# Per-gather completion semaphores in a ring, and pacing of the later embedding gathers on the Pool queue

A Trainium2 kernel in raw Bass, reviewed for correctness before it was run.

## The reference

~~~python
import numpy as np
import jax
import jax.numpy as jnp
def _softmax(x, axis=-1):
    return jax.nn.softmax(x, axis=axis)
def _gelu(x):
    return jax.nn.gelu(x, approximate=True)
def _silu(x):
    return jax.nn.silu(x)
def _sigmoid(x):
    return jax.nn.sigmoid(x)
def _layernorm(x, axis=-1, eps=1e-05):
    m = jnp.mean(x, axis=axis, keepdims=True)
    v = jnp.var(x, axis=axis, keepdims=True)
    return (x - m) / jnp.sqrt(v + eps)
def _scatter_add(tgt, idx, src, axis=0):
    return tgt.at[idx].add(src)
def _segment_sum(src, seg, n):
    return jax.ops.segment_sum(src, seg, n)
kernel_name = 'mk_dlrm_tower_d1_rec_r8_5bc315'
def setup_inputs(seed: int=0):
    np.random.seed(seed)
    _w = jnp.asarray
    def _rec_inputs():
        import jax
        import jax.numpy as jnp
        _tk = jax.random.key(seed)
        ids = jnp.stack([jax.random.randint(jax.random.fold_in(_tk, 200 + f), (512,), 0, v, jnp.int32) for f, v in enumerate([12500, 1000, 1250, 12500, 125000, 1250, 12500, 12500, 1250, 1000, 1000, 1000, 1250, 1250, 1250, 1000, 1250, 12500, 1250, 1250, 1250, 1000, 1000, 1250, 1250, 1000])], axis=1)
        tbl_0 = 0.05 * jax.random.normal(jax.random.fold_in(_tk, 500 + 0), (12500, 128), jnp.float32)
        tbl_1 = 0.05 * jax.random.normal(jax.random.fold_in(_tk, 500 + 1), (1000, 128), jnp.float32)
        tbl_2 = 0.05 * jax.random.normal(jax.random.fold_in(_tk, 500 + 2), (1250, 128), jnp.float32)
        tbl_3 = 0.05 * jax.random.normal(jax.random.fold_in(_tk, 500 + 3), (12500, 128), jnp.float32)
        tbl_4 = 0.05 * jax.random.normal(jax.random.fold_in(_tk, 500 + 4), (125000, 128), jnp.float32)
        tbl_5 = 0.05 * jax.random.normal(jax.random.fold_in(_tk, 500 + 5), (1250, 128), jnp.float32)
        tbl_6 = 0.05 * jax.random.normal(jax.random.fold_in(_tk, 500 + 6), (12500, 128), jnp.float32)
        tbl_7 = 0.05 * jax.random.normal(jax.random.fold_in(_tk, 500 + 7), (12500, 128), jnp.float32)
        tbl_8 = 0.05 * jax.random.normal(jax.random.fold_in(_tk, 500 + 8), (1250, 128), jnp.float32)
        tbl_9 = 0.05 * jax.random.normal(jax.random.fold_in(_tk, 500 + 9), (1000, 128), jnp.float32)
        tbl_10 = 0.05 * jax.random.normal(jax.random.fold_in(_tk, 500 + 10), (1000, 128), jnp.float32)
        tbl_11 = 0.05 * jax.random.normal(jax.random.fold_in(_tk, 500 + 11), (1000, 128), jnp.float32)
        tbl_12 = 0.05 * jax.random.normal(jax.random.fold_in(_tk, 500 + 12), (1250, 128), jnp.float32)
        tbl_13 = 0.05 * jax.random.normal(jax.random.fold_in(_tk, 500 + 13), (1250, 128), jnp.float32)
        tbl_14 = 0.05 * jax.random.normal(jax.random.fold_in(_tk, 500 + 14), (1250, 128), jnp.float32)
        tbl_15 = 0.05 * jax.random.normal(jax.random.fold_in(_tk, 500 + 15), (1000, 128), jnp.float32)
        tbl_16 = 0.05 * jax.random.normal(jax.random.fold_in(_tk, 500 + 16), (1250, 128), jnp.float32)
        tbl_17 = 0.05 * jax.random.normal(jax.random.fold_in(_tk, 500 + 17), (12500, 128), jnp.float32)
        tbl_18 = 0.05 * jax.random.normal(jax.random.fold_in(_tk, 500 + 18), (1250, 128), jnp.float32)
        tbl_19 = 0.05 * jax.random.normal(jax.random.fold_in(_tk, 500 + 19), (1250, 128), jnp.float32)
        tbl_20 = 0.05 * jax.random.normal(jax.random.fold_in(_tk, 500 + 20), (1250, 128), jnp.float32)
        tbl_21 = 0.05 * jax.random.normal(jax.random.fold_in(_tk, 500 + 21), (1000, 128), jnp.float32)
        tbl_22 = 0.05 * jax.random.normal(jax.random.fold_in(_tk, 500 + 22), (1000, 128), jnp.float32)
        tbl_23 = 0.05 * jax.random.normal(jax.random.fold_in(_tk, 500 + 23), (1250, 128), jnp.float32)
        tbl_24 = 0.05 * jax.random.normal(jax.random.fold_in(_tk, 500 + 24), (1250, 128), jnp.float32)
        tbl_25 = 0.05 * jax.random.normal(jax.random.fold_in(_tk, 500 + 25), (1000, 128), jnp.float32)
        _rk = jax.random.fold_in(_tk, 7)
        r_dense_features = -0.000520686 + 1.00062 * jax.random.normal(jax.random.fold_in(_rk, 101), (512, 128), jnp.float32)
        W_top1 = 0.0405887 * jax.random.normal(jax.random.fold_in(_tk, 801), (607, 512), jnp.float32)
        W_top2 = 0.0441942 * jax.random.normal(jax.random.fold_in(_tk, 802), (512, 256), jnp.float32)
        W_top3 = 0.0625 * jax.random.normal(jax.random.fold_in(_tk, 803), (256, 1), jnp.float32)
        b_top1 = jnp.zeros((512,), jnp.float32)
        b_top2 = jnp.zeros((256,), jnp.float32)
        return (r_dense_features, ids, tbl_0, tbl_1, tbl_2, tbl_3, tbl_4, tbl_5, tbl_6, tbl_7, tbl_8, tbl_9, tbl_10, tbl_11, tbl_12, tbl_13, tbl_14, tbl_15, tbl_16, tbl_17, tbl_18, tbl_19, tbl_20, tbl_21, tbl_22, tbl_23, tbl_24, tbl_25, W_top1, b_top1, W_top2, b_top2, W_top3)
    r_dense_features, ids, tbl_0, tbl_1, tbl_2, tbl_3, tbl_4, tbl_5, tbl_6, tbl_7, tbl_8, tbl_9, tbl_10, tbl_11, tbl_12, tbl_13, tbl_14, tbl_15, tbl_16, tbl_17, tbl_18, tbl_19, tbl_20, tbl_21, tbl_22, tbl_23, tbl_24, tbl_25, W_top1, b_top1, W_top2, b_top2, W_top3 = _rec_inputs()
    def _L0_rec_setup():
        import jax, jax.numpy as jnp
        import numpy as np
        NUM_SPARSE = 26
        EMBED_DIM = 128
        BATCH = 2048
        key = jax.random.key(seed)
        k1, k2 = jax.random.split(key)
        dense_features = jax.random.normal(k1, (BATCH, EMBED_DIM), dtype=jnp.float32)
        sparse_features = jax.random.normal(k2, (BATCH, NUM_SPARSE, EMBED_DIM), dtype=jnp.float32)
        return {'dense_features': dense_features, 'sparse_features': sparse_features}
    _L0_rec_all = _L0_rec_setup()
    _L0_rec_in = {k: v for k, v in _L0_rec_all.items() if k in ()}
    del _L0_rec_all
    return {'r_dense_features': r_dense_features, 'ids': ids, 'tbl_0': tbl_0, 'tbl_1': tbl_1, 'tbl_2': tbl_2, 'tbl_3': tbl_3, 'tbl_4': tbl_4, 'tbl_5': tbl_5, 'tbl_6': tbl_6, 'tbl_7': tbl_7, 'tbl_8': tbl_8, 'tbl_9': tbl_9, 'tbl_10': tbl_10, 'tbl_11': tbl_11, 'tbl_12': tbl_12, 'tbl_13': tbl_13, 'tbl_14': tbl_14, 'tbl_15': tbl_15, 'tbl_16': tbl_16, 'tbl_17': tbl_17, 'tbl_18': tbl_18, 'tbl_19': tbl_19, 'tbl_20': tbl_20, 'tbl_21': tbl_21, 'tbl_22': tbl_22, 'tbl_23': tbl_23, 'tbl_24': tbl_24, 'tbl_25': tbl_25, 'W_top1': W_top1, 'b_top1': b_top1, 'W_top2': W_top2, 'b_top2': b_top2, 'W_top3': W_top3}
def reference(r_dense_features, ids, tbl_0, tbl_1, tbl_2, tbl_3, tbl_4, tbl_5, tbl_6, tbl_7, tbl_8, tbl_9, tbl_10, tbl_11, tbl_12, tbl_13, tbl_14, tbl_15, tbl_16, tbl_17, tbl_18, tbl_19, tbl_20, tbl_21, tbl_22, tbl_23, tbl_24, tbl_25, W_top1, b_top1, W_top2, b_top2, W_top3):
    import jax
    import jax.numpy as jnp
    def _L0_rec_ref(dense_features, sparse_features):
        import jax, jax.numpy as jnp
        import numpy as np
        NUM_SPARSE = 26
        EMBED_DIM = 128
        BATCH = 2048
        F = NUM_SPARSE + 1
        combined = jnp.concatenate([dense_features[:, None, :], sparse_features], axis=1)
        interactions = jnp.einsum('bfd,bgd->bfg', combined, combined)
        iu, ju = jnp.triu_indices(F, k=1)
        interactions_flat = interactions[:, iu, ju]
        return jnp.concatenate([dense_features, interactions_flat], axis=1)
    e = jnp.stack([tbl_0[ids[:, 0]], tbl_1[ids[:, 1]], tbl_2[ids[:, 2]], tbl_3[ids[:, 3]], tbl_4[ids[:, 4]], tbl_5[ids[:, 5]], tbl_6[ids[:, 6]], tbl_7[ids[:, 7]], tbl_8[ids[:, 8]], tbl_9[ids[:, 9]], tbl_10[ids[:, 10]], tbl_11[ids[:, 11]], tbl_12[ids[:, 12]], tbl_13[ids[:, 13]], tbl_14[ids[:, 14]], tbl_15[ids[:, 15]], tbl_16[ids[:, 16]], tbl_17[ids[:, 17]], tbl_18[ids[:, 18]], tbl_19[ids[:, 19]], tbl_20[ids[:, 20]], tbl_21[ids[:, 21]], tbl_22[ids[:, 22]], tbl_23[ids[:, 23]], tbl_24[ids[:, 24]], tbl_25[ids[:, 25]]], axis=1)
    z = _L0_rec_ref(r_dense_features, e)
    z = z.reshape(z.shape[0], -1)
    h = jnp.concatenate([z, r_dense_features], axis=1)
    h = jnp.maximum(h @ W_top1 + b_top1, 0.0)
    h = jnp.maximum(h @ W_top2 + b_top2, 0.0)
    y = h @ W_top3
    return y
_drawn_inputs = setup_inputs
def setup_inputs(seed=0):
    import zlib
    import numpy as np
    out = dict(_drawn_inputs(seed))
    spreads = {'b_top1': (0.0, 0.1), 'b_top2': (0.0, 0.1)}
    factors = {}
    for name, (base, spread) in spreads.items():
        noise = np.random.default_rng([zlib.crc32(name.encode()), seed]).standard_normal(out[name].shape)
        drawn = base * np.exp(spread * noise) if base else spread * noise
        out[name] = jnp.asarray(drawn.astype(out[name].dtype))
    for name, factor in factors.items():
        out[name] = (out[name] * factor).astype(out[name].dtype)
    return out
~~~

## The kernel before

This version passed the check below.

~~~python
import concourse.bass as bass
from concourse import mybir
from contextlib import ExitStack
F32 = mybir.dt.float32
F32R = mybir.dt.float32r
I32 = mybir.dt.int32
ACT = mybir.ActivationFunctionType
ALU = mybir.AluOpType
P = 128
B = 512
TILES = B // P
ROWS = [12500, 1000, 1250, 12500, 125000, 1250, 12500, 12500, 1250, 1000, 1000, 1000, 1250,
        1250, 1250, 1000, 1250, 12500, 1250, 1250, 1250, 1000, 1000, 1250, 1250, 1000]
NTAB = len(ROWS)
NF = NTAB + 1
SLOTS = 32
ONE_HOT = [1, 9, 10, 11, 2, 15, 5, 21, 22, 25]
GATHERED = [f for f in range(NTAB) if f not in ONE_HOT]
KP = P
CHUNKS = [-(-ROWS[f] // P) for f in ONE_HOT]
MAXC = max(CHUNKS)
CHUNK0 = [sum(CHUNKS[:i]) for i in range(len(ONE_HOT) + 1)]
NOH, NG = len(ONE_HOT), len(GATHERED)
SLOT_FEATURE = [0] + [f + 1 for f in GATHERED] + [f + 1 for f in ONE_HOT]
GROUPS_AHEAD = 5
UNIT = 32
NCK = B // UNIT
PER_GATHER = P // UNIT
GROUP = NG // PER_GATHER
assert GROUP * PER_GATHER == NG and NG * UNIT == B
NG_COL = NF
QUADS = P // 32
Q = P // QUADS
CHUNK_Q = 8
NCH = Q // CHUNK_Q
FLAT_W = NF - 1
FLAT = NF * FLAT_W
BAND = 14
BAND_ROWS = NF
NBAND = BAND_ROWS * BAND
KT, KR = 3, 9 * BAND
ONE_AT = NBAND - BAND
assert KT * KR == NBAND and BAND_ROWS * NF - BAND < FLAT + BAND
def band_pair(n):
    if n >= ONE_AT:
        return (NF - 1, n - ONE_AT - 1) if n > ONE_AT else None
    row, e = divmod(n, BAND)
    return divmod(NF * (row + 1) - BAND + e, FLAT_W)
HALVES, HB = 2, B // 2
H1, H2 = 512, 256
N1, N2 = H1 // P, H2 // P
K1 = KT + 1
OH_RING, IDS_RING = 8, 4
WARM_UP = 9
def pair_rows_of_w1():
    rows, seen = [], set()
    for k in range(KT):
        for pair in [band_pair(n) for n in range(k * KR, (k + 1) * KR)] + [None] * (P - KR):
            row = None
            if pair and pair[0] != pair[1]:
                i, j = sorted(SLOT_FEATURE[s] for s in pair)
                if (i, j) not in seen:
                    seen.add((i, j))
                    row = P + i * NF - i * (i + 1) // 2 + (j - i - 1)
            rows.append(row)
    assert len(seen) == NF * (NF - 1) // 2
    return rows
BIAS_ROW = ONE_AT // KR * P + ONE_AT % KR
ACT_CHUNK = [(i, c) for i in range(NOH) for c in ((4, 8) if CHUNKS[i] > 8 else (5,))]
DVE_CHUNK = [(i, c) for i in range(NOH) for c in range(CHUNKS[i]) if (i, c) not in ACT_CHUNK]
def chunks_made(chunks, i):
    return len([k for k in chunks if k[0] <= i])
PIECES = [[(0, 4), (4, CHUNKS[0])]] + [[(0, c)] for c in CHUNKS[1:]]
def pieces_split(i, c=None):
    return sum(len(p) for p in PIECES[:i]) + len([p for p in PIECES[i] if c is None or p[0] <= c])
AFTER_TABLE = {1: 0, 2: 1, 3: 2, 4: 3, 5: 4, 7: 5, 8: 6, 9: 7}
LOOK_ORDER = [("dense",)] + [("group", c) for c in AFTER_TABLE.values()]
LOOK_ORDER += [("group", 8), ("group", 9), ("turn", 0), ("group", 10), ("group", 11), ("turn", 1)]
LOOK_ORDER += [("group", 12), ("turn", 2), ("group", 13), ("group", 14), ("group", 15)]
LOOK_ORDER += [("layer2", 0, 0), ("layer2", 0, 1), ("turn", 3), ("layer3", 0)]
LOOK_ORDER += [("layer2", 1, 0), ("layer2", 1, 1), ("layer3", 1)]
LOOK = {what: n for n, what in enumerate(LOOK_ORDER)}
assert [k[1] for k in LOOK_ORDER if k[0] == "group"] == list(range(NCK))
def look_on_act(what):
    return what[0] == "layer2" or (what[0] == "group" and what[1] % 2 == 1)
LOOK_ACT = [w for w in LOOK_ORDER if look_on_act(w)]
LOOK_DVE = [w for w in LOOK_ORDER if not look_on_act(w)]
LATE_ORDER = [("table", i) for i in range(NOH)]
for _h in range(HALVES):
    LATE_ORDER += [("layer1", _h, 0), ("layer1", _h, 1)]
LATE = {what: n for n, what in enumerate(LATE_ORDER)}
def late_on_act(what):
    return what[0] == "table"
LATE_ACT = [w for w in LATE_ORDER if late_on_act(w)]
LATE_DVE = [w for w in LATE_ORDER if not late_on_act(w)]
ROWS_OUT = 3 * 32 + NF
def build(nc, dense, ids_rows, ids_bcast, gathered, padded, w1, w2, b2, w3, out):
    with ExitStack() as ctx:
        def sb(name, shape, dt=F32):
            return ctx.enter_context(nc.sbuf_tensor(name, shape, dt))
        def sem(name):
            return ctx.enter_context(nc.semaphore(name))
        idx_parts = sb("idx_parts", [P, 2, NCK * GROUP], I32)
        idx = sb("idx", [P, NCK * GROUP], I32)
        ids = sb("ids", [P, IDS_RING, B], I32)
        row0 = {c: sb(f"row_of_partition_{c}", [P, c]) for c in sorted(set(CHUNKS))}
        x_rows = sb("x_rows", [P, TILES, P])
        e_rows = sb("e_rows", [P, GROUPS_AHEAD, GROUP, P])
        table = sb("table", [P, 2, MAXC, P])
        table_hi = sb("table_hi", [P, 2, MAXC, P], F32R)
        table_lo = sb("table_lo", [P, 2, MAXC, P], F32R)
        onehot = sb("onehot", [P, OH_RING, B], F32R)
        distance = sb("distance", [P, 2, B])
        eT = sb("eT", [P, B, SLOTS])
        x_hi = sb("x_hi", [P, B], F32R)
        x_lo = sb("x_lo", [P, B], F32R)
        dots = sb("dots", [P, 2, NG_COL, Q])
        flip = sb("flip", [P, NG_COL, Q])
        flat = sb("flat", [P, NF - BAND + NF * (BAND_ROWS - 1)])
        band = sb("band", [P, 2, NBAND])
        pT_hi = sb("pT_hi", [P, KT, HB], F32R)
        pT_lo = sb("pT_lo", [P, KT, HB], F32R)
        w1_raw = sb("w1_raw", [P, K1 + 1, H1])
        w1_hi = sb("w1_hi", [P, K1, H1], F32R)
        w1_lo = table_lo[:, :, :, :].rearrange("p a c d -> p (a c d)")[:, 0:K1 * H1].rearrange(
            "p (k n) -> p k n", n=H1)
        w2_raw = sb("w2_raw", [P, N1, H2])
        w2_hi = sb("w2_hi", [P, N1, H2], F32R)
        w2_lo = onehot[:, 4:6, :].rearrange("p a (k n) -> p (a k) n", n=H2)
        w3_sb = sb("w3_sb", [P, N2])
        b2_sb = sb("b2_sb", [P, N2])
        h1_hi = onehot[:, 0:2, :].rearrange("p a (k b) -> p (a k) b", b=HB)
        h1_lo = onehot[:, 2:4, :].rearrange("p a (k b) -> p (a k) b", b=HB)
        h2 = sb("h2", [P, N2, HB])
        y = sb("y", [1, B])
        ident = sb("ident", [P, P])
        one_col = sb("one_col", [P, P])
        look = ctx.enter_context(nc.psum_tensor("look", [P, 2, B], F32))
        gram = ctx.enter_context(nc.psum_tensor("gram", [P, 2, CHUNK_Q, P], F32))
        late = ctx.enter_context(nc.psum_tensor("late", [P, 2, B], F32))
        idx_in = sem("idx_in")
        ids_in = [sem(f"ids_in{k}") for k in range(IDS_RING)]
        table0_in = [sem(f"table0_in{k}") for k in range(2)]
        table_in = [sem(f"table_in{k}") for k in range(2)]
        x_in = sem("x_in")
        w_in = sem("w_in")
        rows_in = [sem(f"rows_in{c}") for c in range(NCK)]
        idx_ready = sem("idx_ready")
        y_out = sem("y_out")
        ident_ready = sem("ident_ready")
        row0_ready = sem("row0_ready")
        pads_ready = sem("pads_ready")
        hi_ready = sem("hi_ready")
        lo_ready = sem("lo_ready")
        distance_ready = sem("distance_ready")
        dots_zero = sem("dots_zero")
        flip_ready = sem("flip_ready")
        flat_ready = sem("flat_ready")
        band_ready = sem("band_ready")
        band_one = sem("band_one")
        act_warm = sem("act_warm")
        onehot_act = sem("onehot_act")
        onehot_dve = sem("onehot_dve")
        onehot_used = sem("onehot_used")
        look_full = sem("look_full")
        look_act = sem("look_act")
        look_dve = sem("look_dve")
        x_hi_ready = sem("x_hi_ready")
        w_sum = sem("w_sum")
        w_hi = sem("w_hi")
        w_lo = sem("w_lo")
        gram_full = sem("gram_full")
        dots_act = sem("dots_act")
        dots_dve = sem("dots_dve")
        late_full = sem("late_full")
        late_act = sem("late_act")
        late_dve = sem("late_dve")
        pT_hi_ready = sem("pT_hi_ready")
        h1_hi_ready = sem("h1_hi_ready")
        block = ctx.enter_context(nc.Block())
        def wait_look_done(eng, what):
            if look_on_act(what):
                eng.wait_ge(look_act, LOOK_ACT.index(what) + 1)
            else:
                eng.wait_ge(look_dve, LOOK_DVE.index(what) + 1)
        def wait_look_full(eng, what):
            eng.wait_ge(look_full, LOOK[what] + 1)
        def wait_late_done(eng, what):
            if late_on_act(what):
                eng.wait_ge(late_act, LATE_ACT.index(what) + 1)
            else:
                eng.wait_ge(late_dve, LATE_DVE.index(what) + 1)
        def wait_late_full(eng, what):
            eng.wait_ge(late_full, LATE[what] + 1)
        def wait_onehot_free(eng, free):
            if free < 0:
                return
            k = max(a for a in range(NOH) if CHUNK0[a] <= free)
            if free == CHUNK0[k + 1] - 1:
                wait_late_full(eng, ("table", k))
            else:
                eng.wait_ge(onehot_used, free + 1 - k)
        @block.sync
        def _(sp):
            def load_table(i):
                c = CHUNKS[i]
                if i >= 2:
                    sp.wait_ge(lo_ready, pieces_split(i - 2))
                sp.dma_start(table[0:KP, i % 2, 0:c, :],
                             padded[i].rearrange("(p c) d -> p c d", c=c)).then_inc(table_in[i % 2], 16)
            def load_ids(i):
                if i >= IDS_RING:
                    sp.wait_ge(onehot_dve, chunks_made(DVE_CHUNK, i - IDS_RING))
                    sp.wait_ge(onehot_act, chunks_made(ACT_CHUNK, i - IDS_RING))
                sp.dma_start(ids[:, i % IDS_RING, :], ids_bcast[ONE_HOT[i]:ONE_HOT[i] + 1, :].to_broadcast([P, B])
                             ).then_inc(ids_in[i % IDS_RING], 16)
            load_ids(0)
            for k, (a, c) in enumerate(PIECES[0]):
                sp.dma_start(table[0:KP, 0, a:c, :], padded[0].rearrange(
                    "(p c) d -> p c d", c=CHUNKS[0])[:, a:c, :]).then_inc(table0_in[k], 16)
            load_ids(1)
            load_table(1)
            sp.dma_start(x_rows[:, :, :], dense.rearrange("(t p) d -> p t d", p=P)).then_inc(x_in, 16)
            load_ids(2)
            load_ids(3)
            for i in range(2, NOH):
                load_table(i)
                if i + 2 < NOH:
                    load_ids(i + 2)
                if i == NOH - 1:
                    sp.dma_start(w1_raw[:, :, :], w1).then_inc(w_in, 16)
                    sp.dma_start(w2_raw[:, :, :], w2).then_inc(w_in, 16)
                    sp.dma_start(b2_sb[:, :], b2).then_inc(w_in, 16)
                    sp.dma_start(w3_sb[:, :], w3).then_inc(w_in, 16)
            wait_look_done(sp, ("layer3", HALVES - 1))
            sp.dma_start(out, y[:, :]).then_inc(y_out, 16)
            sp.wait_ge(y_out, 16)
        @block.gpsimd
        def _(pool):
            for c in sorted(row0):
                pool.iota(row0[c][:, :], pattern=[[1, c]], base=0, channel_multiplier=c,
                          allow_small_or_imprecise_dtypes=True).then_inc(row0_ready, 1)
            pool.memset(one_col[:, :], 1.0).then_inc(ident_ready, 1)
            pool.wait_ge(ident_ready, 1)
            pool.affine_select(out=ident[:, :], in_=one_col[:, :], compare_op=ALU.is_equal, fill=0.0,
                               base=0, pattern=[[-1, P]], channel_multiplier=1).then_inc(ident_ready, 1)
            pool.wait_ge(idx_ready, 1)
            for c in range(NCK):
                if c >= GROUPS_AHEAD:
                    wait_look_full(pool, ("group", c - GROUPS_AHEAD))
                for k in range(GROUP):
                    n = c * GROUP + k
                    pool.indirect_dma_start(
                        out=e_rows[:, c % GROUPS_AHEAD, k, :], out_offset=None, in_=gathered[:, :],
                        in_offset=bass.IndirectOffsetOnAxis(ap=idx[:, n:n + 1], axis=0)
                    ).then_inc(rows_in[c], 16)
        eT_flat = eT[:, :, :].rearrange("d b s -> d (b s)")
        @block.tensor
        def _(pe):
            def look_bank(what):
                n = LOOK[what]
                if n >= 2:
                    wait_look_done(pe, LOOK_ORDER[n - 2])
                return look[:, n % 2, :]
            def late_bank(what):
                n = LATE[what]
                if n >= 2:
                    wait_late_done(pe, LATE_ORDER[n - 2])
                return late[:, n % 2, :]
            def turn_dense():
                pe.wait_ge(ident_ready, 2)
                pe.wait_ge(x_in, 16)
                bank = look_bank(("dense",))
                for t in range(TILES):
                    last = pe.transpose(bank[:, t * P:(t + 1) * P], x_rows[:, t, :], ident[:, :])
                last.then_inc(look_full, 1)
            def one_hot_product(i):
                bank = late_bank(("table", i))
                for c in range(CHUNKS[i]):
                    if c in [a for a, _ in PIECES[i]]:
                        pe.wait_ge(hi_ready, pieces_split(i, c))
                        pe.wait_ge(lo_ready, pieces_split(i, c))
                    if (i, c) in ACT_CHUNK:
                        pe.wait_ge(onehot_act, ACT_CHUNK.index((i, c)) + 1)
                    else:
                        pe.wait_ge(onehot_dve, DVE_CHUNK.index((i, c)) + 1)
                    hot = onehot[0:KP, (CHUNK0[i] + c) % OH_RING, :]
                    pe.matmul(bank, table_hi[0:KP, i % 2, c, :], hot, start=c == 0, stop=False)
                    last = pe.matmul(bank, table_lo[0:KP, i % 2, c, :], hot, start=False, stop=c == CHUNKS[i] - 1)
                    if c < CHUNKS[i] - 1:
                        last.then_inc(onehot_used, 1)
                last.then_inc(late_full, 1)
            def turn_group(c):
                bank = look_bank(("group", c))
                pe.wait_ge(rows_in[c], 16 * GROUP)
                for k in range(GROUP):
                    last = pe.transpose(bank[:, k * P:(k + 1) * P], e_rows[:, c % GROUPS_AHEAD, k, :], ident[:, :])
                last.then_inc(look_full, 1)
            def gram_chunk(n):
                upto = LOOK["group", n]
                if n == 0:
                    wait_late_done(pe, ("table", NOH - 1))
                    pe.wait_ge(pads_ready, 1)
                pe.wait_ge(look_act, len([w for w in LOOK_ACT if LOOK[w] <= upto]))
                pe.wait_ge(look_dve, len([w for w in LOOK_DVE if LOOK[w] <= upto]))
                if n >= 2:
                    pe.wait_ge(dots_act, n - 1)
                    pe.wait_ge(dots_dve, n - 1)
                for q in range(CHUNK_Q):
                    b = n * UNIT + q * QUADS
                    last = pe.matmul(gram[0:ROWS_OUT, n % 2, q, 0:QUADS * NG_COL],
                                     eT_flat[:, b * SLOTS:b * SLOTS + ROWS_OUT],
                                     eT[:, b:b + QUADS, 0:NG_COL], start=True, stop=True)
                last.then_inc(gram_full, 1)
            def turn_pairs(t):
                bank = look_bank(("turn", t))
                pe.wait_ge(band_ready, 2 * (t + 1))
                for k in range(KT):
                    last = pe.transpose(bank[0:KR, k * P:(k + 1) * P], band[:, t % 2, k * KR:(k + 1) * KR], ident[:, :])
                last.then_inc(look_full, 1)
            def layer1_out(bank, n):
                return bank[:, (n % 2) * HB:(n % 2 + 1) * HB]
            def layer1_dense(h):
                if h == 0:
                    pe.wait_ge(w_hi, K1)
                    pe.wait_ge(w_lo, K1)
                cols = slice(h * HB, (h + 1) * HB)
                for i in range(2):
                    bank = late_bank(("layer1", h, i))
                    for n in (2 * i, 2 * i + 1):
                        o, rows = layer1_out(bank, n), slice(n * P, (n + 1) * P)
                        pe.matmul(o, w1_hi[:, KT, rows], x_hi[:, cols], start=n % 2 == 0, stop=False,
                                  skip_group_check=True)
                        pe.matmul(o, w1_lo[:, KT, rows], x_hi[:, cols], start=False, stop=False,
                                  skip_group_check=True)
                        pe.matmul(o, w1_hi[:, KT, rows], x_lo[:, cols], start=False, stop=False,
                                  skip_group_check=True)
            def layer1_pairs(h):
                def products(i, weights, pairs, last_of_bank):
                    bank = late[:, LATE["layer1", h, i] % 2, :]
                    for n in (2 * i, 2 * i + 1):
                        rows = slice(n * P, (n + 1) * P)
                        for k in range(KT):
                            for w in weights:
                                last = pe.matmul(layer1_out(bank, n), w[0:KR, k, rows], pairs[0:KR, k, :], start=False,
                                                 stop=last_of_bank and k == KT - 1, skip_group_check=True)
                    return last
                for i in range(2):
                    if i == 0:
                        pe.wait_ge(pT_hi_ready, 2 * (h + 1))
                    products(i, (w1_hi, w1_lo), pT_hi, False)
                    if i == 0:
                        wait_look_done(pe, ("turn", 2 * h + 1))
                    products(i, (w1_hi,), pT_lo, True).then_inc(late_full, 1)
            def layer2(h):
                if h == 0:
                    pe.wait_ge(w_hi, K1 + N1)
                    pe.wait_ge(w_lo, K1 + N1)
                banks = [look_bank(("layer2", h, n)) for n in range(N2)]
                def step(n, k):
                    o = banks[n][:, 0:HB]
                    rows = slice(n * P, (n + 1) * P)
                    pe.matmul(o, w2_hi[:, k, rows], h1_hi[:, k, :], start=k == 0, stop=False)
                    pe.matmul(o, w2_hi[:, k, rows], h1_lo[:, k, :], start=False, stop=False)
                    return pe.matmul(o, w2_lo[:, k, rows], h1_hi[:, k, :], start=False, stop=k == N1 - 1)
                wait_late_done(pe, ("layer1", h, 0))
                for n in range(N2):
                    for k in (0, 1):
                        step(n, k)
                wait_late_done(pe, ("layer1", h, 1))
                for n in range(N2):
                    for k in (2, 3):
                        last = step(n, k)
                    last.then_inc(look_full, 1)
            def layer3(h):
                bank = look_bank(("layer3", h))
                for k in range(N2):
                    wait_look_done(pe, ("layer2", h, k))
                    last = pe.matmul(bank[0:1, 0:HB], w3_sb[:, k:k + 1], h2[:, k, :], start=k == 0, stop=k == N2 - 1)
                last.then_inc(look_full, 1)
            pe.wait_ge(ident_ready, 2)
            for _ in range(WARM_UP):
                pe.matmul(gram[:, 0, 0, :], ident[:, :], ident[:, :], start=True, stop=True)
            for i in range(NOH):
                one_hot_product(i)
                if i in AFTER_TABLE:
                    turn_group(AFTER_TABLE[i])
                if i == 0:
                    turn_dense()
            gram_chunk(0)
            gram_chunk(1)
            turn_group(8)
            gram_chunk(2)
            gram_chunk(3)
            gram_chunk(4)
            gram_chunk(5)
            turn_group(9)
            gram_chunk(6)
            turn_pairs(0)
            gram_chunk(7)
            turn_group(10)
            gram_chunk(8)
            gram_chunk(9)
            turn_group(11)
            gram_chunk(10)
            turn_pairs(1)
            layer1_dense(0)
            gram_chunk(11)
            layer1_pairs(0)
            turn_group(12)
            gram_chunk(12)
            turn_pairs(2)
            turn_group(13)
            gram_chunk(13)
            layer1_dense(1)
            turn_group(14)
            gram_chunk(14)
            turn_group(15)
            gram_chunk(15)
            layer2(0)
            turn_pairs(3)
            layer3(0)
            layer1_pairs(1)
            layer2(1)
            layer3(1)
        def group_copy(eng, copy, c, done):
            what = ("group", c)
            wait_look_full(eng, what)
            copy(eT[:, c * UNIT:(c + 1) * UNIT, 1:1 + NG],
                 look[:, LOOK[what] % 2, :].rearrange("d (f b) -> d b f", f=NG)).then_inc(done, 1)
        def dots_copy(copy, t, c, j):
            n = t * NCH + c
            rows = slice(32 * j, min(32 * j + 32, ROWS_OUT))
            q0 = c * CHUNK_Q
            return copy(dots[rows, t % 2, :, q0:q0 + CHUNK_Q],
                        gram[rows, n % 2, :, j * NG_COL:(j + 1) * NG_COL].rearrange("f q g -> f g q"))
        def turned(t):
            cols = slice(t % 2 * P, (t % 2 + 1) * P)
            src = look[0:KR, LOOK["turn", t] % 2, 0:KT * P].rearrange("p (k j q) -> p k j q", k=KT, j=QUADS)
            return [src] + [x[0:KR, :, cols].rearrange("p k (q j) -> p k j q", j=QUADS) for x in (pT_hi, pT_lo)]
        def w_piece(k):
            if k < K1:
                return w1_raw[:, k, :], w1_hi[:, k, :], w1_lo[:, k, :]
            return w2_raw[:, k - K1, :], w2_hi[:, k - K1, :], w2_lo[:, k - K1, :]
        @block.scalar
        def _(act):
            def copy(dst, src):
                return act.activation(dst, src, ACT.Copy)
            def split_hi(i):
                if i >= 2:
                    wait_late_full(act, ("table", i - 2))
                for k, (a, c) in enumerate(PIECES[i]):
                    if i == 0:
                        act.wait_ge(table0_in[k], 16)
                    else:
                        act.wait_ge(table_in[i % 2], 16 * (i // 2 + i % 2))
                    copy(table_hi[0:KP, i % 2, a:c, :], table[0:KP, i % 2, a:c, :]).then_inc(hi_ready, 1)
            def one_hot(i, c):
                n = ACT_CHUNK.index((i, c))
                free = CHUNK0[i] + c - OH_RING
                act.activation(distance[0:KP, n % 2, :], ids[0:KP, i % IDS_RING, :], ACT.Abs,
                               bias=row0[CHUNKS[i]][0:KP, c:c + 1], scale=-1.0).then_inc(distance_ready, 1)
                wait_onehot_free(act, free)
                act.wait_ge(distance_ready, n + 1)
                act.activation(onehot[0:KP, (free + OH_RING) % OH_RING, :], distance[0:KP, n % 2, :], ACT.Relu,
                               bias=1.0, scale=-1.0).then_inc(onehot_act, 1)
            def table_copy(i):
                wait_late_full(act, ("table", i))
                copy(eT[:, :, 1 + NG + i], late[:, LATE["table", i] % 2, :]).then_inc(late_act, 1)
            act.dma_start(idx_parts[:, :, :], ids_rows).then_inc(idx_in, 16)
            act.wait_ge(band_one, 1)
            copy(distance[0:1, 0, 0:1], band[0:1, 0, ONE_AT:ONE_AT + 1]).then_inc(act_warm, 1)
            act.wait_ge(row0_ready, len(row0))
            split_hi(0)
            def group(c):
                group_copy(act, copy, c, look_act)
            def early_group(i):
                if i in AFTER_TABLE and look_on_act(("group", AFTER_TABLE[i])):
                    group(AFTER_TABLE[i])
            def one_hots(i):
                act.wait_ge(ids_in[i % IDS_RING], 16 * (i // IDS_RING + 1))
                for a, c in ACT_CHUNK:
                    if a == i:
                        one_hot(i, c)
            act.wait_ge(act_warm, 1)
            one_hots(0)
            for i in range(NOH):
                if i + 1 < NOH:
                    split_hi(i + 1)
                if i == 1:
                    wait_look_full(act, ("dense",))
                    bank = look[:, LOOK["dense",] % 2, :]
                    copy(eT[:, :, 0], bank)
                    copy(x_hi[:, :], bank).then_inc(x_hi_ready, 1)
                if i >= 1:
                    table_copy(i - 1)
                early_group(i - 1)
                if i + 1 < NOH:
                    one_hots(i + 1)
            table_copy(NOH - 1)
            early_group(NOH - 1)
            act.wait_ge(w_in, 16 * 4)
            act.wait_ge(w_sum, 1)
            def dots_chunk(n):
                t, c = divmod(n, NCH)
                if t >= 2 and c == 0:
                    act.wait_ge(flip_ready, t - 1)
                act.wait_ge(gram_full, n + 1)
                dots_copy(copy, t, c, 0)
                dots_copy(copy, t, c, 1).then_inc(dots_act, 1)
            def w_split(k):
                raw, hi, _ = w_piece(k)
                copy(hi, raw).then_inc(w_hi, 1)
            def turn_hi(t):
                if t == 2:
                    wait_late_full(act, ("layer1", 0, 1))
                wait_look_full(act, ("turn", t))
                src, hi, _ = turned(t)
                copy(hi, src).then_inc(pT_hi_ready, 1)
            def h1_split(h):
                if h:
                    wait_look_full(act, ("layer2", h - 1, N2 - 1))
                for i in range(2):
                    wait_late_full(act, ("layer1", h, i))
                    act.activation(h1_hi[:, 2 * i:2 * i + 2, :], late[:, LATE["layer1", h, i] % 2, :].rearrange(
                        "n (k b) -> n k b", k=2), ACT.Relu).then_inc(h1_hi_ready, 1)
            def h2_relu(h):
                if h:
                    wait_look_full(act, ("layer3", h - 1))
                for n in range(N2):
                    wait_look_full(act, ("layer2", h, n))
                    act.activation(h2[:, n, :], look[:, LOOK["layer2", h, n] % 2, 0:HB],
                                   ACT.Relu, bias=b2_sb[:, n:n + 1]).then_inc(look_act, 1)
            for n in range(6):
                dots_chunk(n)
                w_split(n)
            group(9)
            dots_chunk(6)
            w_split(6)
            turn_hi(0)
            dots_chunk(7)
            w_split(7)
            dots_chunk(8)
            dots_chunk(9)
            group(11)
            dots_chunk(10)
            turn_hi(1)
            dots_chunk(11)
            h1_split(0)
            dots_chunk(12)
            turn_hi(2)
            group(13)
            dots_chunk(13)
            dots_chunk(14)
            group(15)
            dots_chunk(15)
            h2_relu(0)
            turn_hi(3)
            h1_split(1)
            h2_relu(1)
        @block.vector
        def _(dve):
            copy = dve.tensor_copy
            def split_lo(i):
                for a, c in PIECES[i]:
                    dve.wait_ge(hi_ready, pieces_split(i, a))
                    dve.tensor_tensor(table_lo[0:KP, i % 2, a:c, :], table[0:KP, i % 2, a:c, :],
                                      table_hi[0:KP, i % 2, a:c, :].bitcast(F32), ALU.subtract
                                      ).then_inc(lo_ready, 1)
            def one_hot(i, c):
                n = CHUNK0[i] + c
                wait_onehot_free(dve, n - OH_RING)
                dve.tensor_scalar(onehot[0:KP, n % OH_RING, :], ids[0:KP, i % IDS_RING, :],
                                  row0[CHUNKS[i]][0:KP, c:c + 1], None, ALU.is_equal).then_inc(onehot_dve, 1)
            dve.memset(band[:, :, ONE_AT:ONE_AT + 1], 1.0).then_inc(band_one, 1)
            dve.memset(eT[:, :, NF:SLOTS], 0.0).then_inc(pads_ready, 1)
            dve.wait_ge(idx_in, 16)
            dve.tensor_tensor(idx[:, :], idx_parts[:, 0, :], idx_parts[:, 1, :], ALU.add).then_inc(idx_ready, 1)
            dve.wait_ge(row0_ready, len(row0))
            def group(c):
                group_copy(dve, copy, c, look_dve)
            def early_group(i):
                if i in AFTER_TABLE and not look_on_act(("group", AFTER_TABLE[i])):
                    group(AFTER_TABLE[i])
            def one_hots(i, mine):
                for c in mine:
                    one_hot(i, c)
            mine = [c for a, c in DVE_CHUNK if a == 0]
            dve.wait_ge(ids_in[0], 16)
            one_hots(0, mine[:2])
            split_lo(0)
            one_hots(0, mine[2:])
            for i in range(NOH):
                if i + 1 < NOH:
                    split_lo(i + 1)
                    dve.wait_ge(ids_in[(i + 1) % IDS_RING], 16 * ((i + 1) // IDS_RING + 1))
                    one_hots(i + 1, [c for a, c in DVE_CHUNK if a == i + 1])
                if i == 1:
                    dve.wait_ge(x_hi_ready, 1)
                    dve.tensor_tensor(x_lo[:, :], look[:, LOOK["dense",] % 2, :], x_hi[:, :].bitcast(F32),
                                      ALU.subtract).then_inc(look_dve, 1)
                if i == 2:
                    dve.memset(dots[3 * 32:, :, :, :], 0.0).then_inc(dots_zero, 1)
                early_group(i - 1)
            dve.wait_ge(w_in, 16 * 4)
            dve.tensor_tensor(w1_raw[:, KT, :], w1_raw[:, KT, :], w1_raw[:, KT + 1, :], ALU.add
                              ).then_inc(w_sum, 1)
            early_group(NOH - 1)
            def dots_chunk(n):
                t, c = divmod(n, NCH)
                if n == 0:
                    dve.wait_ge(dots_zero, 1)
                dve.wait_ge(gram_full, n + 1)
                dots_copy(copy, t, c, 2)
                dots_copy(copy, t, c, 3).then_inc(dots_dve, 1)
            def w_split(k):
                raw, hi, lo = w_piece(k)
                dve.wait_ge(w_hi, k + 1)
                dve.tensor_tensor(lo, raw, hi.bitcast(F32), ALU.subtract).then_inc(w_lo, 1)
            def flip_tile(t):
                if t >= 2:
                    wait_look_full(dve, ("turn", t - 2))
                dve.wait_ge(dots_act, (t + 1) * NCH)
                dve.wait_ge(dots_dve, (t + 1) * NCH)
                dve.transpose(flip[:, :, :], dots[:, t % 2, :, :]).then_inc(flip_ready, 1)
                dve.wait_ge(flip_ready, t + 1)
                copy(flat[:, 0:FLAT].rearrange("p (g f) -> p g f", f=FLAT_W), flip[:, :, 0:FLAT_W]).then_inc(flat_ready, 1)
                copy(band[:, t % 2, ONE_AT + 1:], flip[:, NF - 1, 0:BAND - 1]).then_inc(band_ready, 1)
                dve.wait_ge(flat_ready, t + 1)
                copy(band[:, t % 2, 0:ONE_AT].rearrange("p (g e) -> p g e", e=BAND),
                     flat[:, NF - BAND:].rearrange("p (g e) -> p g e", e=NF)[:, :, 0:BAND]).then_inc(band_ready, 1)
            def turn_lo(t):
                dve.wait_ge(pT_hi_ready, t + 1)
                src, hi, lo = turned(t)
                dve.tensor_tensor(lo, src, hi.bitcast(F32), ALU.subtract).then_inc(look_dve, 1)
            def h1_rest(h):
                for i in range(2):
                    dve.wait_ge(h1_hi_ready, 2 * h + i + 1)
                    rows = slice(2 * i, 2 * i + 2)
                    dve.scalar_tensor_tensor(out=h1_lo[:, rows, :],
                                             in0=late[:, LATE["layer1", h, i] % 2, :].rearrange(
                                                 "n (k b) -> n k b", k=2),
                                             scalar=0.0, in1=h1_hi[:, rows, :].bitcast(F32),
                                             op0=ALU.max, op1=ALU.subtract).then_inc(late_dve, 1)
            def y_copy(h):
                wait_look_full(dve, ("layer3", h))
                copy(y[0:1, h * HB:(h + 1) * HB], look[0:1, LOOK["layer3", h] % 2, 0:HB]).then_inc(look_dve, 1)
            dots_chunk(0)
            w_split(0)
            dots_chunk(1)
            w_split(1)
            group(8)
            dots_chunk(2)
            w_split(2)
            dots_chunk(3)
            w_split(3)
            flip_tile(0)
            for n in (4, 5, 6):
                dots_chunk(n)
                w_split(n)
            turn_lo(0)
            dots_chunk(7)
            w_split(7)
            flip_tile(1)
            group(10)
            dots_chunk(8)
            dots_chunk(9)
            dots_chunk(10)
            turn_lo(1)
            dots_chunk(11)
            flip_tile(2)
            h1_rest(0)
            group(12)
            dots_chunk(12)
            turn_lo(2)
            dots_chunk(13)
            group(14)
            dots_chunk(14)
            dots_chunk(15)
            flip_tile(3)
            turn_lo(3)
            y_copy(0)
            h1_rest(1)
            y_copy(1)
def kernel(**inputs):
    import numpy as np
    import concourse.bacc as bacc
    from concourse.bass_utils import run_bass_kernel_spmd
    ids = np.ascontiguousarray(inputs["ids"])
    w1 = np.ascontiguousarray(inputs["W_top1"])
    npairs = NF * (NF - 1) // 2
    w1_rows = np.zeros(((K1 + 1) * P, H1), w1.dtype)
    w1_rows[BIAS_ROW] = inputs["b_top1"]
    for n, r in enumerate(pair_rows_of_w1()):
        if r is not None:
            w1_rows[n] = w1[r]
    w1_rows[KT * P:K1 * P] = w1[0:P]
    w1_rows[K1 * P:] = w1[P + npairs:]
    bases = np.cumsum([0] + [ROWS[f] for f in GATHERED])[:NG]
    order = ids[:, GATHERED].reshape(NCK, UNIT, GROUP, PER_GATHER).transpose(3, 1, 0, 2).reshape(P, NCK * GROUP)
    starts = np.broadcast_to(bases.reshape(1, GROUP, PER_GATHER, 1), (NCK, GROUP, PER_GATHER, UNIT))
    starts = starts.transpose(2, 3, 0, 1).reshape(P, NCK * GROUP).astype(ids.dtype)
    arrays = {
        "dense": np.ascontiguousarray(inputs["r_dense_features"]),
        "ids_rows": np.ascontiguousarray(np.stack([order, starts], axis=1)),
        "ids_bcast": np.ascontiguousarray(ids.T),
        "w1": np.ascontiguousarray(w1_rows.reshape(K1 + 1, P, H1).transpose(1, 0, 2)),
        "w2": np.ascontiguousarray(np.asarray(inputs["W_top2"]).reshape(N1, P, H2).transpose(1, 0, 2)),
        "b2": np.ascontiguousarray(np.asarray(inputs["b_top2"]).reshape(N2, P).T),
        "w3": np.ascontiguousarray(np.asarray(inputs["W_top3"]).reshape(N2, P).T),
    }
    arrays["gathered"] = np.concatenate([np.asarray(inputs[f"tbl_{f}"]) for f in GATHERED], axis=0)
    for f, c in zip(ONE_HOT, CHUNKS):
        rows = np.asarray(inputs[f"tbl_{f}"])
        arrays[f"tbl_{f}"] = np.zeros((P * c, P), rows.dtype)
        arrays[f"tbl_{f}"][:ROWS[f]] = rows
    nc = bacc.Bacc("TRN2", target_bir_lowering=False, num_devices=1)
    ap = {name: nc.dram_tensor(f"in_{name}", a.shape, mybir.dt.from_np(a.dtype), kind="ExternalInput").ap()
          for name, a in arrays.items()}
    out = nc.dram_tensor("out_y", (1, B), F32, kind="ExternalOutput").ap()
    build(nc, ap["dense"], ap["ids_rows"], ap["ids_bcast"], ap["gathered"],
          [ap[f"tbl_{f}"] for f in ONE_HOT], ap["w1"], ap["w2"], ap["b2"], ap["w3"], out)
    r = run_bass_kernel_spmd(nc, [{f"in_{name}": a for name, a in arrays.items()}], core_ids=[0])
    return r.results[0]["out_y"].reshape(B, 1)
~~~

## The change

The change replaces one completion semaphore per group of four gathers with a ring of eight semaphores, one per gather. TensorE can then transpose each block of gathered rows as soon as that block lands, without waiting for the whole group. From group 9 on, Pool holds each gather back until the gather two places earlier has landed, so that late gathers do not crowd the DMA engines.

~~~diff
--- before.py
+++ after.py
@@ -23,8 +23,9 @@
 NOH, NG = len(ONE_HOT), len(GATHERED)
 SLOT_FEATURE = [0] + [f + 1 for f in GATHERED] + [f + 1 for f in ONE_HOT]
 GROUPS_AHEAD = 5
 UNIT = 32
+PACED_FROM, IN_FLIGHT = 9, 2
 NCK = B // UNIT
 PER_GATHER = P // UNIT
 GROUP = NG // PER_GATHER
 assert GROUP * PER_GATHER == NG and NG * UNIT == B
@@ -143,9 +144,9 @@
         table0_in = [sem(f"table0_in{k}") for k in range(2)]
         table_in = [sem(f"table_in{k}") for k in range(2)]
         x_in = sem("x_in")
         w_in = sem("w_in")
-        rows_in = [sem(f"rows_in{c}") for c in range(NCK)]
+        gather_in = [sem(f"gather_in{k}") for k in range(2 * GROUP)]
         idx_ready = sem("idx_ready")
         y_out = sem("y_out")
         ident_ready = sem("ident_ready")
         row0_ready = sem("row0_ready")
@@ -249,12 +250,15 @@
                 if c >= GROUPS_AHEAD:
                     wait_look_full(pool, ("group", c - GROUPS_AHEAD))
                 for k in range(GROUP):
                     n = c * GROUP + k
+                    if c >= PACED_FROM:
+                        before = n - IN_FLIGHT
+                        pool.wait_ge(gather_in[before % len(gather_in)], 16 * (before // len(gather_in) + 1))
                     pool.indirect_dma_start(
                         out=e_rows[:, c % GROUPS_AHEAD, k, :], out_offset=None, in_=gathered[:, :],
                         in_offset=bass.IndirectOffsetOnAxis(ap=idx[:, n:n + 1], axis=0)
-                    ).then_inc(rows_in[c], 16)
+                    ).then_inc(gather_in[n % len(gather_in)], 16)
         eT_flat = eT[:, :, :].rearrange("d b s -> d (b s)")
         @block.tensor
         def _(pe):
             def look_bank(what):
@@ -291,10 +295,11 @@
                         last.then_inc(onehot_used, 1)
                 last.then_inc(late_full, 1)
             def turn_group(c):
                 bank = look_bank(("group", c))
-                pe.wait_ge(rows_in[c], 16 * GROUP)
                 for k in range(GROUP):
+                    n = c * GROUP + k
+                    pe.wait_ge(gather_in[n % len(gather_in)], 16 * (n // len(gather_in) + 1))
                     last = pe.transpose(bank[:, k * P:(k + 1) * P], e_rows[:, c % GROUPS_AHEAD, k, :], ident[:, :])
                 last.then_inc(look_full, 1)
             def gram_chunk(n):
                 upto = LOOK["group", n]
~~~

## The check

The check is the build for the chip, then a run in the instruction-level simulator with its race detector on. The run must end, and the outputs must be finite and agree with the reference within bounds. The ways it can end:

A. it passes
B. a data race: two accesses to the same memory (SBUF, PSUM or DRAM) that nothing orders, a PSUM bank conflict among them
C. a semaphore race: a wait that different increments can meet, or an increment or clear that is not ordered with a wait and can change what the wait sees
D. deadlock or hang: instructions wait on each other for ever, whether the build finds the cycle, the simulator stops, or the run times out
E. NaN or inf turns up in an output or on the way
F. wrong values: finite, but they differ from the reference by more than the check allows
G. a read of memory that was never written or still holds another tile's data, or an access out of bounds
H. the build refuses the kernel: no space, an operand or instruction that the hardware rules do not allow, or a check of the builder such as low-precision accumulation
I. the chip stops the program with an error

## The review, before the run

The arithmetic is unchanged. Only the gathers' completion signalling and issue times differ, so the risk lies in `gather_in`.

**Counts.** `NCK = 16` and `GROUP = 4` give gathers n = 0..63. `gather_in` has 8 entries, and gather n increments entry n % 8 by 16. Each entry therefore serves 8 gathers and ends at 128. The consumer waits for `16 * (n // len(gather_in) + 1)`, which is the right total if a semaphore's gathers complete strictly one after another.

**Reuse of a semaphore while it is in flight (least trusted).** Gathers n and n + 8 share an entry, so group c shares with group c + 2. Pool's only early throttle is `if c >= GROUPS_AHEAD: wait_look_full(pool, ("group", c - GROUPS_AHEAD))`, which allows five groups ahead. Groups 0 to 4 are issued with no wait between them.

Entry 0 then has gathers 0, 8 and 16 outstanding together. TensorE's first wait in `turn_group(0)` is `gather_in[0] >= 16`. Up to 48 increments can be on the way, and nothing says that the first 16 belong to gather 0.

The Trainium skill's DMA page says a DMA's 16 increments come from engines that finish independently. It also says two DMAs in flight on one semaphore can satisfy the earlier wait before the earlier data has landed. Sharing the Pool queue does not order their completions.

At c = 5, Pool waits for group 0 to be turned. Gathers 20..23 share entries with 12..15 of group 3, which that wait does not cover. The same holds for groups 6, 7 and 8 against 4, 5 and 6.

**Does pacing close it?** It starts at n = 36 and first waits for gather 34, then 35, 36 and so on. From gather 42 onward the previous user of the entry (34 and up) has been waited for before reissue. Gathers 36 to 41 share with 28 to 33, which Pool's wait for gather 34's full count covers, but gather 35 shares with 27, which Pool has not waited for. Pool's own waits are sound: when it waits for n - 2, gather n + 6 has not been issued, so every outstanding increment is needed. The pacing therefore protects the late gathers and leaves TensorE's waits for gathers 0..27 ambiguous.

The old code gave each group its own `rows_in[c]` and waited for the full 64, so no partial count mattered. Elsewhere the kernel keeps the same discipline. `table0_in` has one semaphore per piece, and the `ids_in` and `table_in` rings reload only after consumers have passed their earlier waits.

**Data buffers.** A slot of `e_rows` is rewritten only after `look_full` for group c - 5, so the write-after-read is ordered. The read-after-write from gather to transpose depends on the ambiguous wait, so a data-race report is possible instead of a semaphore one. If the simulator completes the Pool queue in order and adds 16 at once, values stay right, and only the race detector can object.

**Deadlock.** Every pacing wait names an earlier gather already issued, and its value is reachable: gather 34 needs 80 on entry 2, supplied by 2, 10, 18, 26 and 34. TensorE's turn order is unchanged, and group c - 5 never depends on group c. No cycle was found.

**Shapes and indices.** `idx[:, n:n + 1]` and the slot `e_rows[:, c % GROUPS_AHEAD, k, :]` are as before. `turn_group` fills four disjoint 128-column parts of one bank, and only the last transpose increments `look_full`. TensorE executes in order, so this is safe.

**Numerics and build.** No operand, dtype, PSUM bank or accumulation flag changed. The semaphore count falls by 8.

**Remaining doubt.** A detector that treats DMAs of one Pool queue as completing in order would accept the ring.

A 0.27, B 0.06, C 0.61, D 0.02, E 0.005, F 0.01, G 0.015, H 0.005, I 0.005

Forecast: C

## The result

The version failed with a semaphore race.

~~~text
SemaphoreRace: PE (I-413) waits for semaphore $111 gather_in0 >= 16, which can be met by Pool (I-111) (incremented it to 16) and also by Pool (I-159) (incremented it to 48): on hardware the wait may pass after either.
~~~

## The repair

A later version passed the same check. Against the failing version:

~~~diff
--- before.py
+++ after.py
@@ -145,7 +145,7 @@
         table_in = [sem(f"table_in{k}") for k in range(2)]
         x_in = sem("x_in")
         w_in = sem("w_in")
-        gather_in = [sem(f"gather_in{k}") for k in range(2 * GROUP)]
+        gather_in = [sem(f"gather_in{k}") for k in range(GROUPS_AHEAD * GROUP)]
         idx_ready = sem("idx_ready")
         y_out = sem("y_out")
         ident_ready = sem("ident_ready")
~~~

## Why

The cause is the size of the ring, set by `gather_in = [sem(f"gather_in{k}") for k in range(2 * GROUP)]`, against how far Pool may run ahead. With `GROUP = 4` the ring has 8 entries. Gathers n and n + 8 add 16 to the same entry, so group c shares its four entries with group c + 2.

Once the gathers have started, and until pacing begins, only `if c >= GROUPS_AHEAD: wait_look_full(pool, ("group", c - GROUPS_AHEAD))` holds Pool back, and `GROUPS_AHEAD` is 5. Pool may issue groups 0 to 4, gathers 0 to 19, before TensorE has turned anything. Pacing begins at group 9, gather 36, so it does not touch these.

The message can be counted out. Entry 0 is raised by gathers 0, 8, 16, 24 and so on. TensorE's wait is `pe.wait_ge(gather_in[n % len(gather_in)], 16 * (n // len(gather_in) + 1))`. A wait for 16 on entry 0 arises only for n = 0, the first block of `turn_group(0)`. That is the PE instruction named.

Each gather adds 16, so "incremented it to 16" is the entry's first increment and "incremented it to 48" its third. Taken in issue order these are gathers 0 and 16, and gather 16 is the first of group 4. No line orders gather 16 after TensorE's wait, or after the landing of gather 0. The wait can therefore be met by increments that do not all come from the gather whose rows it guards.

The repair is one line: `gather_in = [sem(f"gather_in{k}") for k in range(GROUPS_AHEAD * GROUP)]`, a ring of 20. Now gathers n and n + 20 share an entry, so group c shares with group c + 5.

Before Pool issues group c + 5, the unchanged `wait_look_full` makes it wait for group c to be turned. TensorE raises `look_full` for group c only after waiting for all four of that group's gathers. The earlier gather has landed and its wait has passed before the next increment of that entry can start. At most one gather is in flight per entry, so this cures the fault and does not merely quiet the checker. Each semaphore also now matches one slot of `e_rows`, since n % 20 equals (c % 5) * 4 + k.

Twenty is tight for this throttle. With 16 entries group c would share with group c - 4, which that throttle does not wait for (not run).

The pacing and the per-block waits in `turn_group` stay as they were and pass, so neither is a fault in itself. Pool's pacing waits also stay sound with 20 entries: when Pool waits for gather n - 2, the next user of that entry, n + 18, has not been issued.

Two things are not settled. The message does not show why the third increment is named and not the second, from gather 8. It reports one wait only. By the code, the waits for gathers 0 to 27 were all exposed in the same way, but no run lists them.

## On a chip

It could do harm on a chip: the Trainium skill's DMA page says the 16 increments of a DMA come from engines that finish independently, and reports stale data on trn2 when two DMAs in flight shared a semaphore. Here TensorE could transpose rows of `e_rows` that had not fully landed and so give wrong embeddings without an error. This rests on that page and the code; no chip run of this kernel is shown.

## The review in hindsight

The review forecast C and named the cause. The deciding step set the ring length against the run-ahead: "Gathers n and n + 8 share an entry, so group c shares with group c + 2", against a throttle of five groups. It picked out TensorE's wait for `gather_in[0] >= 16` with gathers 0, 8 and 16 outstanding and "Up to 48 increments", which are the two values in the tool's message.

It also tested whether the pacing closes the gap and found that it starts too late, leaving the waits for gathers 0 to 27 ambiguous. It kept 0.27 on a pass because the checker might treat the Pool queue as completing in order. The run showed that it did not accept this ring. The review stopped short of saying what ring length the existing throttle supports, which was the repair: five groups of four.

## What to carry to other kernels

When one semaphore per transfer becomes a ring, compare the ring's length with the number of transfers the issuer may have outstanding. Check that some wait orders the previous user's consumer before each entry is raised again. Where the ring is indexed like the data buffer's slots, check whether the wait that protects a slot also comes after every wait on that slot's semaphore. A larger threshold on each lap does not replace that ordering, because increments from a later transfer can fill an earlier one's count.
